# A change to a kernel

A Trainium2 kernel in Tile for eight cores. Each change is traced through the code before it is run; then its result is given, and at the end why.

## The inputs

From the reference program:

~~~python
kernel_name = 'mk_perceiver_d1_seqx_r4_216559'
~~~

The reference program's inputs, by name, type and shape, before any split over the cores:

~~~text
x: bfloat16 [1, 256, 512]
ctx_512: bfloat16 [1, 4096, 128]
L0_xattn_Wq: bfloat16 [2048, 512]
L0_xattn_w_kc_q: bfloat16 [16, 128, 384]
L0_xattn_w_kc_kv: bfloat16 [16, 128, 128]
L0_xattn_W_qr: bfloat16 [16, 384, 64]
L0_xattn_W_kr: bfloat16 [16, 128, 64]
L0_xattn_Wo: bfloat16 [512, 2048]
L0_attn_ln_w: bfloat16 [512]
L0_attn_ln_b: bfloat16 [512]
L0_attn_W_in: bfloat16 [512, 1536]
L0_attn_W_out: bfloat16 [512, 512]
L0_ffn_w1: bfloat16 [1408, 512]
L0_ffn_w2: bfloat16 [512, 1408]
L0_ffn_w3: bfloat16 [1408, 512]
~~~

## The kernel

This version passes the check below.

~~~python
from contextlib import ExitStack
import numpy as np
import ml_dtypes
from concourse import mybir
import concourse.bass as bass
from concourse.mybir import AluOpType as A, ActivationFunctionType as AF, AxisListType as AX, EngineType as ET
BF = mybir.dt.bfloat16
F32 = mybir.dt.float32
G8 = [list(range(8))]
ALLAX = ("core_a", "core_b", "hbm")
MAGIC = 12582912.0
EPS = 1e-5
SYNC = mybir.DependencyInfo(mybir.DependencyClass.Sync, mybir.DependencyReason.DATA)
def input_shard_spec():
    return {
        "ctx_512": (None, ALLAX, None),
        "L0_xattn_Wq": (ALLAX, None),
        "L0_xattn_w_kc_q": (ALLAX, None, None),
        "L0_xattn_w_kc_kv": (ALLAX, None, None),
        "L0_xattn_W_qr": (ALLAX, None, None),
        "L0_xattn_W_kr": (ALLAX, None, None),
        "L0_xattn_Wo": (None, ALLAX),
        "L0_ffn_w1": (ALLAX, None),
        "L0_ffn_w3": (ALLAX, None),
        "L0_ffn_w2": (None, ALLAX),
    }
def _tables():
    bf = ml_dtypes.bfloat16
    dim = 384
    inv = 1.0 / 10000.0 ** (np.arange(0, dim, 2, dtype=np.float64) / dim)
    inv = np.repeat(inv, 2)
    tok = np.array([2 * p + qt for qt in range(2) for p in range(128)], dtype=np.float64)
    ang = inv[:, None] * tok[None, :]
    cos, sin = np.cos(ang), np.sin(ang)
    sinp = np.concatenate([sin[192:], -sin[:192]], axis=0)
    qtab = np.stack([cos, sinp], axis=1).reshape(3, 128, 2, 256).transpose(1, 0, 2, 3)
    qtab = np.ascontiguousarray(qtab).reshape(128, 3 * 2 * 256).astype(bf)
    dim = 128
    inv = 1.0 / 10000.0 ** (np.arange(0, dim, 2, dtype=np.float64) / dim)
    inv = np.repeat(inv, 2)
    pos = np.arange(4096, dtype=np.float64)
    ang = pos[:, None] * inv[None, :]
    cos, sin = np.cos(ang), np.sin(ang)
    sins = np.concatenate([-sin[:, :64], sin[:, 64:]], axis=1)
    kvtab = np.stack([cos.reshape(8, 128, 4, 128), sins.reshape(8, 128, 4, 128)], axis=2)
    kvtab = np.ascontiguousarray(kvtab).reshape(8, 128, 1024).astype(bf)
    inv = 1.0 / 10000.0 ** (np.arange(0, 16, 2, dtype=np.float64) / 16)
    pos = np.arange(256, dtype=np.float64)
    ang = np.repeat(pos[:, None] * inv[None, :], 2, axis=1)
    C = np.ones((256, 2, 4, 32))
    C[..., :16] = np.cos(ang)[:, None, None, :]
    S = np.zeros((256, 2, 4, 16))
    sg = np.sin(ang) * np.tile([-1.0, 1.0], 8)[None, :]
    S[:] = sg[:, None, None, :]
    sc = 1.0 / np.sqrt(32.0)
    C[:, 0] *= sc
    S[:, 0] *= sc
    tab = np.concatenate([C.reshape(256, 256), S.reshape(256, 128)], axis=1)
    rtab = np.zeros((8, 128, 384), np.float32)
    for r in range(8):
        for g in range(4):
            rtab[r, 32 * g:32 * g + 32] = tab[32 * r:32 * r + 32]
    return qtab, kvtab, rtab.astype(np.float32)
def _consts():
    bf = ml_dtypes.bfloat16
    ident = np.eye(128, dtype=np.float32)
    sel = np.zeros((128, 2, 4, 32), np.float32)
    for r in range(8):
        for a in range(16):
            for qt in range(2):
                sel[16 * r + a, qt, :, 2 * a + qt] = 1.0
    i32 = np.tile(np.eye(32, dtype=np.float32), (4, 4))
    bones = np.kron(np.eye(4, dtype=np.float32), np.ones((32, 32), np.float32))
    return np.concatenate([ident, sel.reshape(128, 256), i32, bones], axis=1).astype(bf)
def kernel(tc, ins, outs):
    nc = tc.nc
    V, S, P, T = nc.vector, nc.scalar, nc.gpsimd, nc.tensor
    qtab_h, kvtab_h, rtab_h = _tables()
    cst_h = _consts()
    d_qtab = nc.inline_tensor(qtab_h, name="qtab")
    d_kvtab = nc.inline_tensor(kvtab_h, name="kvtab")
    d_rtab = nc.inline_tensor(rtab_h, name="rtab")
    d_cst = nc.inline_tensor(cst_h, name="cstb")
    x = ins["x"]
    ctx = ins["ctx_512"]
    Wq = ins["L0_xattn_Wq"]
    wkcq = ins["L0_xattn_w_kc_q"]
    wkckv = ins["L0_xattn_w_kc_kv"]
    Wqr = ins["L0_xattn_W_qr"]
    Wkr = ins["L0_xattn_W_kr"]
    Wo = ins["L0_xattn_Wo"]
    Win = ins["L0_attn_W_in"]
    Wout = ins["L0_attn_W_out"]
    lnw = ins["L0_attn_ln_w"]
    lnb = ins["L0_attn_ln_b"]
    w1, w2, w3 = ins["L0_ffn_w1"], ins["L0_ffn_w2"], ins["L0_ffn_w3"]
    out = outs[0]
    def mm(o, l, r, start=True, stop=True):
        return T.matmul(o, lhsT=l, rhs=r, start=start, stop=stop)
    with ExitStack() as stack, tc.sbuf_pool(name="sb", bufs=1) as sb, tc.sbuf_pool(name="wk", bufs=1) as wk, tc.manual_schedule():
        xt = sb.tile([128, 2, 512], BF, name="xt")
        kv = sb.tile([128, 4, 128], BF, name="kv")
        kvt = sb.tile([128, 2, 4, 128], BF, name="kvt")
        cst = sb.tile([128, 640], BF, name="cst")
        wqn = sb.tile([128, 2, 512], BF, name="wqn")
        wkr = sb.tile([128, 2, 64], BF, name="wkr")
        wkcq_t = sb.tile([128, 2, 384], BF, name="wkcq_t")
        qtab = sb.tile([128, 3, 2, 256], BF, name="qtab")
        wqr = sb.tile([128, 3, 2, 64], BF, name="wqr")
        wkv_t = sb.tile([128, 2, 128], BF, name="wkv_t")
        wo_t = sb.tile([128, 4, 256], BF, name="wo_t")
        xr4 = sb.tile([128, 512], BF, name="xr4")
        rtab = sb.tile([128, 384], F32, name="rtab")
        win = sb.tile([128, 4, 1536], BF, name="win")
        wout = sb.tile([128, 4, 512], BF, name="wout")
        lr = sb.tile([128, 2, 4], BF, name="lr")
        w1n = sb.tile([88, 2, 512], BF, name="w1n")
        w3n = sb.tile([88, 2, 512], BF, name="w3n")
        w2n = sb.tile([128, 4, 176], BF, name="w2n")
        late = {}
        nc.sync.dma_start(out=xt[:], in_=x[0].rearrange("(p i) d -> p i d", i=2))
        pid = nc.sync.partition_id()
        S.dma_start(out=kv[:], in_=ctx[0].rearrange("(p j) d -> p j d", j=4))
        S.dma_start(out=cst[:, 0:128], in_=d_cst[:, 0:128])
        nc.sync.dma_start(out=kvt[:].rearrange("p s j d -> p s (j d)"), in_=d_kvtab[bass.ds(pid, 1), :, :].rearrange("o p (s f) -> p (o s) f", s=2))
        nc.sync.dma_start(out=wqn[:], in_=Wq.rearrange("(h k) d -> k h d", h=2))
        nc.sync.dma_start(out=wkr[:], in_=Wkr.rearrange("h d r -> d h r"))
        for h in range(2):
            nc.sync.dma_start(out=wqr[:, :, h, :], in_=Wqr[h].rearrange("(c p) r -> p c r", p=128))
        nc.sync.dma_start(out=wkcq_t[:], in_=wkcq.rearrange("h k q -> k h q"))
        nc.sync.dma_start(out=qtab[:], in_=d_qtab[:, :].rearrange("p (c s f) -> p c s f", c=3, s=2))
        nc.sync.dma_start(out=w1n[:], in_=w1.rearrange("(i p) d -> p i d", p=88))
        nc.sync.dma_start(out=w3n[:], in_=w3.rearrange("(i p) d -> p i d", p=88))
        nc.sync.dma_start(out=w2n[:], in_=w2.rearrange("(j p) c -> p j c", p=128))
        ident = cst[:, 0:128]
        sel4 = cst[:, 128:384].rearrange("p (q c t) -> p q (c t)", q=2, c=4)
        i32x4 = cst[:, 384:512]
        bones = cst[:, 512:640]
        c512 = sb.tile([128, 1], BF, name="c512")
        V.memset(c512[:], 1.0 / 512.0)
        wmf = sb.tile([128, 2], F32, name="wmf")
        wmb = sb.tile([128, 2], BF, name="wmb")
        warm = sb.tile([128, 512], BF, name="warm")
        V.memset(warm[:], 0.0)
        onef = sb.tile([128, 128], F32, name="onef")
        V.memset(onef[:], 1.0)
        mhalf = sb.tile([128, 2], F32, name="mhalf")
        V.memset(mhalf[:], -0.5)
        magc = sb.tile([128, 2], F32, name="magc")
        V.memset(magc[:, 0:1], MAGIC)
        V.memset(magc[:, 1:2], -MAGIC)
        wst = sb.tile([128, 4], F32, name="wst")
        V.memset(wst[:], 0.0)
        kvr = sb.tile([128, 4, 130], BF, name="kvr")
        V.memset(kvr[:, :, 128:130], 1.0)
        par = sb.tile([128, 2, 514], BF, name="par")
        P4 = sb.tile([128, 128], F32, name="P4")
        kvTa = sb.tile([128, 256], BF, name="kvTa")
        kvTb = sb.tile([128, 256], BF, name="kvTb")
        KV = [sb.tile([128, 8, 260], BF, name=f"KV{i}") for i in range(2)]
        KT = [sb.tile([128, 8, 256], BF, name=f"KT{i}") for i in range(2)]
        xc = sb.tile([128, 2, 512], BF, name="xc")
        hT = sb.tile([128, 4, 2, 128], BF, name="hT")
        wqT = sb.tile([128, 4, 2, 128], BF, name="wqT")
        qkT = sb.tile([128, 2, 256], BF, name="qkT")
        W2 = sb.tile([128, 3, 2, 64], BF, name="W2")
        wkrT = sb.tile([128, 128], BF, name="wkrT")
        qT = sb.tile([128, 2, 256], BF, name="qT")
        RS = sb.tile([128, 256], F32, name="RS")
        D2 = sb.tile([128, 2, 128], F32, name="D2")
        qr = sb.tile([128, 256], BF, name="qr")
        M = sb.tile([128, 2, 512], BF, name="M")
        Mm = sb.tile([128, 2], BF, name="Mm")
        Q1 = sb.tile([128, 8, 4, 176], BF, name="Q1")
        Q3 = sb.tile([128, 8, 4, 176], BF, name="Q3")
        Q2 = sb.tile([128, 11, 512], BF, name="Q2")
        sn1 = sb.tile([128, 704], BF, name="sn1")
        sn3 = sb.tile([128, 704], BF, name="sn3")
        sA = sb.tile([128, 512], BF, name="sA")
        sB = sb.tile([48, 512], BF, name="sB")
        swb = sb.tile([128, 3], F32, name="swb")
        wp = sb.tile([128, 4, 1536], BF, name="wp")
        wop = sb.tile([128, 4, 512], BF, name="wop")
        wom = sb.tile([128, 4], BF, name="wom")
        bwr = sb.tile([128, 384], F32, name="bwr")
        lwT = sb.tile([128, 8], F32, name="lwT")
        brep = sb.tile([128, 4, 32], BF, name="brep")
        xcL = sb.tile([128, 128], F32, name="xcL")
        xcN = sb.tile([32, 512], BF, name="xcN")
        mux = sb.tile([128, 2], F32, name="mux")
        ctxN = sb.tile([128, 4, 128], BF, name="ctxN")
        ctxT = sb.tile([128, 4, 128], BF, name="ctxT")
        rden = sb.tile([128, 2, 2], F32, name="rden")
        recv = sb.tile([128, 2, 514], BF, name="recv")
        wsr = sb.tile([128, 8, 4], F32, name="wsr")
        KTR = sb.tile([128, 8, 128], BF, name="KTR")
        VR = sb.tile([128, 8, 128], BF, name="VR")
        fr = sb.tile([32, 8, 512], BF, name="fr")
        cc = stack.enter_context(tc.collective(
            replica_groups=G8, sems=17,
            shared_outs=[KT[0][:], KT[1][:], KV[0][:], KV[1][:], wsr[:], Q1[:], Q3[:], recv[:], KTR[:], VR[:], Q2[:], fr[:]]))
        incs = {}
        def send(k, dst, src, **kw):
            incs[k] = cc.remote_dma_broadcast_einops(dst, src, remote_sem=cc.sems[k], **kw)
        def wait(k, t):
            cc.wait_inc(cc.sems[k], incs[k], acquire=[t])
        px_ = stack.enter_context(tc.psum_pool(name="px", bufs=1))
        def X(shape, dt, nm):
            return px_.tile(shape, dt, name=nm, tag="X", bufs=2)
        def OA(shape, dt, nm):
            return px_.tile(shape, dt, name=nm, tag="OA", bufs=1)
        def OB(shape, dt, nm):
            return px_.tile(shape, dt, name=nm, tag="OB", bufs=1)
        def dummy(scr, n, cols=256):
            for _ in range(n):
                mm(scr[:, 0:cols], warm[:, 0:128], warm[:, 0:cols])
        with tc.psum_pool(name="ps", bufs=1) as ps:
            def SS(nm):
                return ps.tile([128, 2, 512], F32, name=nm, tag="S", bufs=2)
            def SB(nm):
                return ps.tile([128, 2, 1024], BF, name=nm, tag="S", bufs=2)
            scr = OA([128, 512], F32, "scr")
            dummy(scr, 8, 512)
            st = wk.tile([128, 6], F32, name="st")
            mv = wk.tile([128, 2], F32, name="mv")
            sx = wk.tile([128, 2], F32, name="sx")
            mu_1 = wk.tile([128, 1], F32, name="mu_1")
            jx = wk.tile([128, 512], BF, name="jx")
            vv = wk.tile([128, 2], F32, name="vv")
            rs = wk.tile([128, 2], F32, name="rs")
            S.copy(jx[:, 0:2], warm[:, 0:2])
            S.activation(jx[:], xt[:, 1, :], AF.Copy, accum_out=sx[:, 0:1])
            V.bn_stats(st[:], xt[:, 0, :])
            V.bn_aggr(mv[:], st[:])
            V.tensor_scalar(mu_1[:], sx[:, 0:1], 1.0 / 512.0, None, A.mult)
            V.tensor_scalar(xc[:, 0, :], xt[:, 0, :], mv[:, 0:1], None, A.subtract)
            V.tensor_scalar(xc[:, 1, :], xt[:, 1, :], mu_1[:], None, A.subtract)
            S.activation(jx[:], xc[:, 1, :], AF.Square, accum_out=sx[:, 1:2])
            kf = kvr[:, :, 0:128]
            t1 = wk.tile([128, 4, 128], BF, name="t1")
            t2 = wk.tile([128, 4, 128], BF, name="t2")
            V.tensor_tensor(t1[:], kv[:], kvt[:, 0], A.mult)
            V.tensor_tensor(t2[:, :, 0:64], kv[:, :, 64:128], kvt[:, 1, :, 0:64], A.mult)
            V.tensor_tensor(t2[:, :, 64:128], kv[:, :, 0:64], kvt[:, 1, :, 64:128], A.mult)
            ph = [SB("ph"), SB("ph")]
            for i in range(2):
                for c in range(4):
                    T.transpose(ph[i][:, 0, c * 128:(c + 1) * 128], xc[:, i, c * 128:(c + 1) * 128], ident)
            S.copy(hT[:, :, 0, :], ph[0][:, 0, 0:512].rearrange("p (c k) -> p c k", c=4))
            V.tensor_copy(hT[:, :, 1, :], ph[1][:, 0, 0:512].rearrange("p (c k) -> p c k", c=4))
            V.tensor_tensor(kf, t1[:], t2[:], A.add)
            V.tensor_scalar(vv[:, 0:1], mv[:, 1:2], EPS, None, A.add)
            V.tensor_scalar(vv[:, 1:2], sx[:, 1:2], 1.0 / 512.0, EPS, A.mult, A.add)
            P.tensor_tensor(rs[:], vv[:], mhalf[:], A.pow)
            P.tensor_copy(W2[0:64, 0:2], wqr[64:128, 1:3])
            P.tensor_copy(W2[0:64, 2], wqr[64:128, 0])
            P.tensor_copy(W2[64:128, 0], wqr[0:64, 2])
            P.tensor_copy(W2[64:128, 1:3], wqr[0:64, 0:2])
            for i in range(2):
                P.tensor_scalar(D2[:, i, :], ident, rs[:, i:i + 1], None, A.mult)
            pw = [OB([128, 512], BF, "pw0"), X([128, 512], BF, "pw1")]
            for h in range(2):
                for c in range(4):
                    T.transpose(pw[h][:, c * 128:(c + 1) * 128], wqn[:, h, c * 128:(c + 1) * 128], ident)
            S.copy(wqT[:, :, 0, :], pw[0][:].rearrange("p (c k) -> p c k", c=4))
            V.tensor_copy(wqT[:, :, 1, :], pw[1][:].rearrange("p (c k) -> p c k", c=4))
            ptr = X([128, 512], BF, "ptr")
            for j in range(4):
                T.transpose(ptr[:, j * 128:(j + 1) * 128], kvr[:, j, 0:128], ident)
            S.copy(kvTa[:], ptr[:, 0:256])
            S.copy(kvTb[:], ptr[:, 256:512])
            send(0, KT[0][:], kvTa[:], repeat="R p f -> S p R f")
            send(1, KV[0][:], kvr[:, 0:2, :].rearrange("p j d -> p (j d)"), repeat="R p f -> S p R f")
            send(2, KT[1][:], kvTb[:], repeat="R p f -> S p R f")
            send(3, KV[1][:], kvr[:, 2:4, :].rearrange("p j d -> p (j d)"), repeat="R p f -> S p R f")
            wait(0, KT[0][:])
            wait(1, KV[0][:])
            wait(2, KT[1][:])
            wait(3, KV[1][:])
            pq = [SS("pq0"), SS("pq1")]
            for h in range(2):
                for c in range(4):
                    mm(pq[h][:, 0, 0:256], wqT[:, c, h, :], hT[:, c, :, :], start=(c == 0), stop=(c == 3))
            V.tensor_copy(qkT[:, 0, :], pq[0][:, 0, 0:256])
            anchor = S.copy(qkT[:, 1, :], pq[1][:, 0, 0:256])
            qcs = []
            ps_ob = OB([128, 1, 512], F32, "pb2")
            def qbig(c, pb):
                for h in range(2):
                    mm(pb[:, 0, h * 256:(h + 1) * 256], wkcq_t[:, h, c * 128:(c + 1) * 128], qkT[:, h, :])
                qb = wk.tile([128, 2, 256], BF, name="qb", bufs=3)
                S.copy(qb[:].rearrange("p h q -> p (h q)"), pb[:, 0, :])
                qc = wk.tile([128, 2, 2, 256], BF, name="qc", bufs=3)
                for v in range(2):
                    eng = P if (c, v) == (0, 1) else V
                    eng.tensor_tensor(qc[:, v], qb[:], qtab[:, c, v:v + 1, :].broadcast_to([128, 2, 256]), A.mult)
                qcs.append(qc)
            pkt = X([128, 128], BF, "pkt")
            T.transpose(pkt[:], wkr[:].rearrange("p h r -> p (h r)"), ident)
            V.tensor_copy(wkrT[:], pkt[:])
            qbig(0, SS("pb0"))
            qbig(1, SS("pb1"))
            qbig(2, ps_ob)
            dummy(scr, 5)
            prs = X([128, 256], F32, "prs")
            pqr = X([128, 256], F32, "pqr")
            order = [(0, 0), (1, 0), (1, 1), None, (2, 0), (0, 1), (2, 1)]
            for cv in order:
                if cv is None:
                    mm(prs[:], onef[:], D2[:].rearrange("p i f -> p (i f)"))
                    S.copy(RS[:], prs[:])
                    continue
                c, v = cv
                for h in range(2):
                    mm(pqr[64 * h:64 * h + 64, :], (wqr, W2)[v][:, c, h, :], qcs[c][:, v, h, :], start=(c == 0 and v == 0), stop=(c == 2 and v == 1))
            V.tensor_tensor(qr[:], pqr[:], RS[:], A.mult)
            jw = wk.tile([128, 1024], BF, name="qo", bufs=2)
            dummy(scr, 2)
            pqt = [SS("pqt0"), SS("pqt1")]
            for h in range(2):
                mm(pqt[h][:, 0, 0:256], wkrT[64 * h:64 * h + 64, :], qr[64 * h:64 * h + 64, :])
            V.tensor_copy(qT[:, 0, :], pqt[0][:, 0, 0:256])
            S.copy(qT[:, 1, :], pqt[1][:, 0, 0:256])
            S.activation(jw[0:88, :], w1n[:].rearrange("p i d -> p (i d)"), AF.Abs, accum_out=wst[0:88, 0:1])
            dummy(scr, 2)
            def later(out_, in_):
                i = nc.sync.dma_start(out=out_, in_=in_)
                tc.add_manual_dep(i.ins, anchor.ins.name, SYNC, reason="after kv")
                return i
            for c in range(4):
                later(xr4[32 * c:32 * c + 32, :], x[0, bass.ds(pid * 32, 32), :])
            later(wo_t[:], Wo.rearrange("(j p) c -> p j c", p=128))
            later(wkv_t[:], wkckv.rearrange("h k d -> k h d"))
            later(wout[:], Wout.rearrange("(j p) f -> p j f", p=128))
            later(lr[:, 0, :], lnw.rearrange("(p b) -> p b", b=4))
            later(lr[:, 1, :], lnb.rearrange("(p b) -> p b", b=4))
            later(cst[:, 128:640], d_cst[:, 128:640])
            later(win[:], Win.rearrange("(p b) n -> p b n", b=4))
            later(rtab[:], d_rtab[bass.ds(pid, 1), :, :].rearrange("o p f -> (o p) f"))
            po = [OA([128, 2, 256], F32, "poA"), OB([128, 2, 256], F32, "poB")]
            def scores(g):
                t, r = g // 8, g % 8
                s_ = SS("s_")
                for l in range(2):
                    mm(s_[:, l, :], KT[t][:, r, l * 128:(l + 1) * 128], qT[:].rearrange("p h q -> p (h q)"))
                pp = wk.tile([128, 2, 512], BF, name="pp", bufs=4)
                S.activation(pp[:], s_[:], AF.Exp)
                return pp
            def av(g, pp):
                t, r = g // 8, g % 8
                for l in range(2):
                    for k in range(4):
                        mm(po[k // 2][:, k % 2, 0:129], pp[:, l, k * 128:(k + 1) * 128],
                           KV[t][:, r, l * 130:l * 130 + 129], start=(g == 0 and l == 0 and k % 2 == 0), stop=(g == 15 and l == 1 and k % 2 == 1))
            isw = wk.tile([128, 3], F32, name="isw")
            def wsum_a():
                V.tensor_reduce(wst[0:88, 1:2], w3n[:].rearrange("p i d -> p (i d)"), AX.X, A.add, apply_absolute_value=True)
                V.tensor_reduce(wst[:, 2:3], w2n[:].rearrange("p j c -> p (j c)"), AX.X, A.add, apply_absolute_value=True)
                send(4, wsr[:], wst[:], repeat="R p f -> S p R f")
                wait(4, wsr[:])
            def wsum_b():
                wsum = late["ws"]
                pwx = X([128, 3], F32, "pwx")
                mm(pwx[:], onef[:], wsum[:])
                V.tensor_scalar(swb[:], pwx[:], 1.0 / (1408.0 * 512.0), EPS, A.mult, A.max)
                V.reciprocal(isw[:], swb[:])
            def M_m():
                pwm = X([128, 2], F32, "pwm")
                for h in range(2):
                    for j in range(4):
                        mm(pwm[:, h:h + 1], wo_t[:, j, h * 128:(h + 1) * 128], c512[:], start=(j == 0), stop=(j == 3))
                V.tensor_copy(wmf[:], pwm[:])
                V.tensor_copy(wmb[:], wmf[:])
            def M_a(h):
                pw_ = X([128, 512], BF, "pw_")
                for j in range(4):
                    T.transpose(pw_[:, j * 128:(j + 1) * 128], wo_t[:, j, h * 128:(h + 1) * 128], ident)
                woT = wk.tile([128, 512], BF, name="woT", bufs=2)
                V.tensor_scalar(woT[:], pw_[:], wmf[:, h:h + 1], None, A.subtract)
                late["woT", h] = woT
            def M_b(h):
                pm = X([128, 512], F32, "pm")
                mm(pm[:], wkv_t[:, h, :], late["woT", h][:])
                V.tensor_copy(M[:, h, :], pm[:])
            def M_c():
                pmm = X([128, 2], F32, "pmm")
                for h in range(2):
                    mm(pmm[:, h:h + 1], wkv_t[:, h, :], wmb[:, h:h + 1])
                V.tensor_copy(Mm[:], pmm[:])
            def quant(wn, k, np_):
                n = wn.shape[1] * wn.shape[2]
                wf = wn[:].rearrange("p i d -> p (i d)")
                qo = wk.tile([128, 1024], BF, name="qo", bufs=2)
                V.tensor_scalar(qo[0:np_, 0:n], wf, isw[0:np_, k:k + 1], 192.0, A.mult, A.add)
                V.tensor_scalar(qo[0:np_, 0:n], qo[0:np_, 0:n], 191.0, 193.0, A.max, A.min)
                late["qo", k] = qo
            def q13(k, sn, Qd, sem):
                qo = late["qo", k]
                px = X([128, 4, 176], BF, "px")
                for i in range(2):
                    for b in range(4):
                        T.transpose(px[:, b, 88 * i:88 * i + 88], qo[0:88, i * 512 + b:(i + 1) * 512:4], ident[0:88, 0:88])
                V.tensor_scalar(sn[:], px[:].rearrange("p c f -> p (c f)"), 192.0, None, A.subtract)
                send(sem, Qd[:].rearrange("p r b f -> p r (b f)"), sn[:], repeat="R p f -> S p R f")
            def w2t():
                qo = late["qo", 2]
                px = X([128, 512], BF, "pxa")
                px2 = X([48, 512], BF, "pxb")
                for j in range(4):
                    T.transpose(px[:, j * 128:(j + 1) * 128], qo[:, j * 176:j * 176 + 128], ident)
                for j in range(4):
                    T.transpose(px2[:, j * 128:(j + 1) * 128], qo[:, j * 176 + 128:j * 176 + 176], ident)
                V.tensor_scalar(sA[:], px[:], 192.0, None, A.subtract)
                V.tensor_scalar(sB[:], px2[:], 192.0, None, A.subtract)
            def rope(src, c0, dst, ns, rr=None, bias=None, o=None, V=V, mid=None):
                o = c0 if o is None else o
                n = 128 * ns
                ka = wk.tile([128, 256], F32, name="ka", bufs=2)
                kb = wk.tile([128, 8, 8, 2], F32, name="kb", bufs=2)
                s0 = src[:, o:o + n]
                sv = s0.rearrange("p (s i w) -> p s i w", s=4 * ns, w=2)
                tv = rtab[:, 256 + c0 // 2:256 + c0 // 2 + n // 2].rearrange("p (s i w) -> p s i w", s=4 * ns, w=2)
                V.tensor_tensor(ka[:, 0:n], s0, rtab[:, c0:c0 + n], A.mult)
                V.tensor_tensor(kb[:, 0:4 * ns, :, 0], sv[:, :, 0:8, 1], tv[:, :, :, 0], A.mult)
                V.tensor_tensor(kb[:, 0:4 * ns, :, 1], sv[:, :, 0:8, 0], tv[:, :, :, 1], A.mult)
                kav = ka[:, 0:n].rearrange("p (s f) -> p s f", s=4 * ns)
                if rr is None:
                    dv = dst.rearrange("p (s f) -> p s f", s=4 * ns)
                    V.tensor_tensor(dv[:, :, 0:16], kav[:, :, 0:16], kb[:, 0:4 * ns].rearrange("p s i w -> p s (i w)"), A.add)
                    V.tensor_copy(dv[:, :, 16:32], kav[:, :, 16:32])
                else:
                    if mid:
                        mid()
                    V.tensor_tensor(kav[:, :, 0:16], kav[:, :, 0:16], kb[:, 0:4 * ns].rearrange("p s i w -> p s (i w)"), A.add)
                    V.scalar_tensor_tensor(dst, ka[:, 0:n], rr, bias, A.mult, A.add)
            def win_a():
                V.tensor_copy(lwT[:].rearrange("p (s b) -> p s b", s=2), lr[:])
                V.tensor_copy(brep[:], lr[:, 1, :].unsqueeze(2).broadcast_to([128, 4, 32]))
            def win_b():
                pbw = X([128, 384], F32, "pbw")
                for b in range(4):
                    for g in range(4):
                        mm(pbw[32 * g:32 * g + 32, :].rearrange("p (s h f) -> p s h f", s=3, h=4), brep[:, b, :],
                           win[:, b, :].rearrange("p (s h g f) -> p s h g f", s=3, h=4, g=4)[:, :, :, g, :], start=(b == 0), stop=(b == 3))
                bws = wk.tile([128, 384], F32, name="bws")
                V.tensor_copy(bws[:], pbw[:])
                rope(bws, 0, bwr[:, 0:256], 2, V=P)
                P.tensor_copy(bwr[:, 256:384], bws[:, 256:384])
            def win_c(b):
                V.tensor_scalar(wp[:, b, :], win[:, b, :], lwT[:, b:b + 1], None, A.mult)
            def side_x():
                st2 = wk.tile([128, 6], F32, name="st2")
                V.bn_stats(st2[:], xr4[:])
                V.bn_aggr(mux[:], st2[:])
                for c in range(4):
                    sl = slice(32 * c, 32 * c + 32)
                    V.tensor_scalar(xcL[sl, :], xr4[sl, c * 128:(c + 1) * 128], mux[sl, 0:1], None, A.subtract)
                V.tensor_scalar(xcN[:], xr4[0:32, :], mux[0:32, 0:1], None, A.subtract)
            def side_wout():
                sm = wk.tile([128, 4], F32, name="sm_")
                jk = wk.tile([128, 1024], BF, name="qa", bufs=1)
                for b in range(4):
                    V.tensor_scalar(jk[:, (b % 2) * 512:(b % 2) * 512 + 512], wout[:, b, :], 0.0, 0.0, A.add, A.add, accum_out=sm[:, b:b + 1])
                nmw = wk.tile([128, 4], F32, name="nmw")
                V.tensor_scalar(nmw[:], sm[:], 1.0 / 512.0, None, A.mult)
                V.tensor_copy(wom[:], nmw[:])
                for b in range(4):
                    P.tensor_scalar(wop[:, b, :], wout[:, b, :], nmw[:, b:b + 1], None, A.subtract)
            def wsum_r():
                wsum = wk.tile([128, 3], F32, name="wsum")
                V.tensor_reduce(wsum[:], wsr[:, :, 0:3].rearrange("p r f -> p f r"), AX.X, A.add)
                late["ws"] = wsum
            sides = {0: [wsum_a], 2: [side_x, lambda: P.tensor_copy(P4[:], i32x4)], 3: [wsum_r, M_m, wsum_b],
                     4: [lambda: quant(w1n, 0, 88), lambda: M_a(0)], 5: [lambda: M_a(1), lambda: quant(w3n, 1, 88)],
                     6: [lambda: q13(0, sn1, Q1, 5), lambda: M_b(0)], 7: [lambda: M_b(1), side_wout], 8: [lambda: q13(1, sn3, Q3, 6), M_c],
                     9: [win_a] + [lambda b=b: win_c(b) for b in range(4)],
                     10: [lambda: quant(w2n, 2, 128)]}
            pps = [scores(0), scores(1)]
            dummy(po[0][:].rearrange("p q f -> p (q f)"), 4)
            for g in range(16):
                if g + 2 < 16:
                    pps.append(scores(g + 2))
                av(g, pps[g])
                for f in sides.get(g, []):
                    f()
            def project(po, pM, first):
                for h in range(2):
                    V.reciprocal(rden[:, h, :], po[h][:, :, 128])
                for qt in range(2):
                    S.activation(ctxN[:, 2 * qt, :], po[0][:, qt, 0:128], AF.Copy, scale=rden[:, 0, qt:qt + 1])
                    V.tensor_scalar(ctxN[:, 2 * qt + 1, :], po[1][:, qt, 0:128], rden[:, 1, qt:qt + 1], None, A.mult)
                pct = [X([128, 256], BF, "pct0"), X([128, 256], BF, "pct1")]
                for qt in range(2):
                    for h in range(2):
                        T.transpose(pct[qt][:, h * 128:(h + 1) * 128], ctxN[:, 2 * qt + h, :], ident)
                if first:
                    rcl = wk.tile([128, 4], F32, name="rcl")
                    req = wk.tile([128, 4], BF, name="req")
                    rqs = wk.tile([128, 1], F32, name="rqs")
                    rdv = rden[:].rearrange("p h q -> p (h q)")
                    V.tensor_scalar(rcl[:], rdv, 1e-28, 1e24, A.max, A.min)
                    V.scalar_tensor_tensor(req[:], rcl[:], 1.0, rdv, A.mult, A.is_equal, accum_out=rqs[:])
                V.tensor_copy(ctxT[:, 0:2, :].rearrange("p k d -> p (k d)"), pct[0][:])
                S.copy(ctxT[:, 2:4, :].rearrange("p k d -> p (k d)"), pct[1][:])
                pM = pM()
                pmn = X([128, 4], F32, "pmn")
                for qt in range(2):
                    for h in range(2):
                        mm(pM[qt], ctxT[:, 2 * qt + h, :], M[:, h, :], start=(h == 0), stop=(h == 1))
                    for h in range(2):
                        mm(pmn[:, qt:qt + 1], ctxT[:, 2 * qt + h, :], Mm[:, h:h + 1], start=(h == 0), stop=(h == 1))
                if first:
                    pfl = pmn[:, 2:3]
                    mm(pfl, onef[:], rqs[:])
                V.tensor_copy(par[:, 0, 0:512], pM[0])
                S.copy(par[:, 1, 0:512], pM[1])
                V.tensor_copy(par[:, :, 512], pmn[:, 0:2])
                if first:
                    V.tensor_scalar(par[:, :, 513], pfl.broadcast_to([128, 2]), 511.5, None, A.is_lt)
            def rescale(po):
                mxp = wk.tile([128, 4, 8], F32, name="mxp")
                nmx = wk.tile([128, 4], F32, name="nmx")
                for h in range(2):
                    for qt in range(2):
                        k = 2 * h + qt
                        for t in range(2):
                            for r in range(0, 8, 2):
                                sm = X([128, 512], F32, "sm")
                                mm(sm[:], qT[:, h, qt * 128:qt * 128 + 128], KT[t][:, r:r + 2, :])
                                V.tensor_reduce(mxp[:, k, 4 * t + r // 2:4 * t + r // 2 + 1], sm[:], AX.X, A.max)
                        V.tensor_reduce(nmx[:, k:k + 1], mxp[:, k, :], AX.X, A.max, negate=True)
                for h in range(2):
                    for qt in range(2):
                        k = 2 * h + qt
                        for t in range(2):
                            for r in range(8):
                                sm = X([128, 256], F32, "sm")
                                mm(sm[:], qT[:, h, qt * 128:qt * 128 + 128], KT[t][:, r, :])
                                pn = wk.tile([128, 256], BF, name="pn", bufs=2)
                                S.activation(pn[:], sm[:], AF.Exp, bias=nmx[:, k:k + 1])
                                ptp = X([128, 256], BF, "ptp")
                                for l in range(2):
                                    T.transpose(ptp[:, l * 128:l * 128 + 128], pn[:, l * 128:l * 128 + 128], ident)
                                ptq = wk.tile([128, 256], BF, name="ptq", bufs=2)
                                V.tensor_copy(ptq[:], ptp[:])
                                for l in range(2):
                                    mm(po[h][:, qt, 0:129], ptq[:, l * 128:l * 128 + 128], KV[t][:, r, l * 130:l * 130 + 129],
                                       start=(qt == 0 and t == 0 and r == 0 and l == 0), stop=(qt == 1 and t == 1 and r == 7 and l == 1))
            project(po, lambda: [SS("pM0")[:, 0, :], SS("pM1")[:, 0, :]], True)
            send(7, recv[:], par[:], rearrange="R (S a) q f -> S (R a) q f")
            wait(7, recv[:])
            win_b()
            w2t()
            R1 = OB([128, 512], F32, "R1")
            mm(R1[:], i32x4[0:32, :], xcN[:], start=True, stop=False)
            px_scr = OA([128, 512], F32, "pxs")
            dummy(px_scr, 2)
        with tc.psum_pool(name="pt", bufs=1, reuse_waits="tile") as pt:
            def B(tag, shape, dt, nm):
                return pt.tile(shape, dt, name=nm, tag=tag, bufs=1)
            def LT(nm):
                return X([128, 130], F32, nm)
            fli = sb.tile([1, 1], mybir.dt.int32, name="fli")
            def tail(first, R1):
                scr = B("D", [128, 512], F32, "scr2")
                L1 = LT("L1")
                for qt in range(2):
                    mm(L1[:, 128:130], sel4[:, qt, :], recv[:, qt, 512:514], start=(qt == 0), stop=(qt == 1))
                for c in range(4):
                    for qt in range(2):
                        mm(L1[32 * c:32 * c + 32, 0:128], sel4[:, qt, 0:32], recv[:, qt, c * 128:(c + 1) * 128], start=(qt == 0), stop=(qt == 1))
                for qt in range(2):
                    mm(R1[:], sel4[:, qt, :], recv[:, qt, 0:512], start=False, stop=(qt == 1))
                Yb = wk.tile([128, 128], BF, name="Yb")
                V.tensor_tensor(Yb[:].rearrange("p (b f) -> p f b", b=4), L1[:, 0:128].rearrange("p (f b) -> p f b", b=4), xcL[:].rearrange("p (f b) -> p f b", b=4), A.add)
                YT = wk.tile([128, 4, 32], BF, name="YT")
                V.transpose(YT[:].rearrange("p b t -> p (b t)"), Yb[:])
                L1s = wk.tile([128, 130], F32, name="L1s")
                jq = wk.tile([128, 512], BF, name="jq")
                ss1 = wk.tile([128, 1], F32, name="ss1")
                S.activation(jq[:], R1[:], AF.Square, accum_out=ss1[:])
                S.copy(L1s[:], L1[:])
                v2 = wk.tile([128, 2], F32, name="v2")
                rr = sb.tile([128, 2], F32, name="rr")
                pK = OA([128, 128], F32, "pK")
                pVQ = B("A", [128, 2, 128], F32, "pVQ")
                for s, dst in ((1, pK[:]), (2, pVQ[:, 1, :]), (0, pVQ[:, 0, :])):
                    for b in range(4):
                        for g in range(4):
                            mm(dst[32 * g:32 * g + 32, :].rearrange("p (h f) -> p h f", h=4), YT[:, b, :],
                               wp[:, b, s * 512:(s + 1) * 512].rearrange("p (h g f) -> p h g f", h=4, g=4)[:, :, g, :], start=(b == 0), stop=(b == 3))
                kf2 = wk.tile([128, 128], BF, name="kf2")
                def rr0():
                    V.tensor_scalar(v2[:, 0:1], ss1[:], (1.0 + EPS) / 512.0, EPS * EPS, A.mult, A.add)
                    P.tensor_tensor(rr[:, 0:1], v2[:, 0:1], mhalf[:, 0:1], A.pow)
                rope(pK, 128, kf2[:], 1, rr[:, 0:1], bwr[:, 128:256], 0, mid=rr0)
                KTs = sb.tile([128, 128], BF, name="KTs")
                V.transpose(KTs[:], kf2[:])
                Vs = sb.tile([128, 128], BF, name="Vs")
                Vf = wk.tile([128, 128], F32, name="Vf")
                S.activation(Vf[:], pVQ[:, 1, :], AF.Copy, scale=rr[:, 0:1])
                send(8 if first else 14, KTR[:], KTs[:], repeat="R p f -> S p R f")
                P.tensor_tensor(Vs[:], Vf[:], bwr[:, 256:384], A.add)
                send(9 if first else 15, VR[:], Vs[:], repeat="R (u a) f -> S (R a) u f", sizes={"a": 16})
                qf = wk.tile([128, 128], BF, name="qf")
                rope(pVQ[:, 0, :], 0, qf[:], 1, rr[:, 0:1], bwr[:, 0:128], 0)
                qTs = wk.tile([128, 128], BF, name="qTs")
                V.transpose(qTs[:], qf[:])
                if first:
                    send(10, Q2[:, 0:8, :], sA[:], repeat="R (u a) f -> S (R a) u f", sizes={"a": 16})
                    send(11, Q2[:, 8:11, :], sB[:], repeat="R (u a) f -> S (R a) u f", sizes={"a": 16})
                wait(8 if first else 14, KTR[:])
                wait(9 if first else 15, VR[:])
                if first:
                    wait(5, Q1[:])
                    wait(6, Q3[:])
                    wait(10, Q2[:, 0:8, :])
                    wait(11, Q2[:, 8:11, :])
                xrc = sb.tile([128, 128], F32, name="xrc")
                xrh = sb.tile([128, 128], BF, name="xrh")
                xrl = sb.tile([128, 128], BF, name="xrl")
                rx1 = wk.tile([128, 1], F32, name="rx1")
                x1c = wk.tile([128, 128], F32, name="x1c")
                mu1 = wk.tile([128, 1], F32, name="mu1")
                P.tensor_tensor(x1c[:], L1s[:, 0:128], xcL[:], A.add)
                P.tensor_tensor(mu1[:], L1s[:, 128:129], mux[:, 0:1], A.add)
                V.tensor_scalar(v2[:, 1:2], ss1[:], 1.0 / 512.0, EPS, A.mult, A.add)
                P.tensor_tensor(rr[:, 1:2], v2[:, 1:2], mhalf[:, 0:1], A.pow)
                if first:
                    P.tensor_copy(fli[:], L1s[0:1, 129:130])
                P.tensor_scalar(rx1[:], rr[:, 1:2], 1.0, None, A.add)
                P.tensor_scalar(xrc[:], x1c[:], rx1[:], None, A.mult)
                P.tensor_copy(xrh[:], xrc[:])
                P.tensor_tensor(xrl[:], xrc[:], xrh[:], A.subtract)
                dummy(scr, 10)
                nm = wk.tile([128, 4], F32, name="nm")
                den = wk.tile([128, 4], F32, name="den")
                Pn = wk.tile([128, 4, 256], BF, name="Pn")
                pS = [B("B", [128, 256], F32, "pS0"), B("C", [128, 256], F32, "pS1"), OB([128, 256], F32, "pS2"), OA([128, 256], F32, "pS3")]
                for hh in range(4):
                    for g in range(4):
                        sl = slice(32 * g, 32 * g + 32)
                        mm(pS[hh][sl, :].rearrange("p (r t) -> p r t", r=8), qTs[sl, 32 * hh:32 * hh + 32], KTR[sl, :, 32 * hh:32 * hh + 32])
                for hh in range(4):
                    V.tensor_reduce(nm[:, hh:hh + 1], pS[hh][:], AX.X, A.max, negate=True)
                    S.activation(Pn[:, hh, :].rearrange("p (i r a) -> p r i a", i=2, r=8), pS[hh][:].rearrange("p (r i a) -> p r i a", r=8, i=2), AF.Exp, bias=nm[:, hh:hh + 1], accum_out=den[:, hh:hh + 1])
                R2 = [B("A", [128, 256], F32, "R2a"), B("D", [128, 256], F32, "R2b")]
                def r2_init(lh, cs):
                    for c in cs:
                        for ch in range(4):
                            mm(R2[c // 2][32 * ch:32 * ch + 32, (c % 2) * 128:(c % 2) * 128 + 128], ident[:, 32 * c:32 * c + 32], (xrh, xrl)[lh][:],
                               start=(c % 2 == 0 and lh == 0), stop=False)
                PTs = wk.tile([128, 4, 2, 128], BF, name="PTs")
                rd = wk.tile([128, 4], F32, name="rd")
                Dq = wk.tile([128, 4, 32], BF, name="Dq")
                RDs = wk.tile([128, 128], F32, name="RDs")
                pP = [X([128, 2, 2, 128], BF, "pP0"), B("B", [128, 2, 2, 128], BF, "pP1")]
                dummy(R2[1], 3)
                for hh in range(4):
                    for i in range(2):
                        T.transpose(pP[hh % 2][:, hh // 2, i, :], Pn[:, hh, i * 128:(i + 1) * 128], ident)
                    (lambda: dummy(R2[1], 1), lambda: dummy(R2[1], 1), lambda: r2_init(0, (0, 1)), lambda: r2_init(0, (2, 3)))[hh]()
                    if hh == 3:
                        V.reciprocal(rd[:], den[:])
                    V.tensor_copy(PTs[:, hh], pP[hh % 2][:, hh // 2])
                V.tensor_tensor(Dq[:], i32x4[:, 0:32].unsqueeze(1).broadcast_to([128, 4, 32]), rd[:].unsqueeze(2).broadcast_to([128, 4, 32]), A.mult)
                pC = B("C", [128, 128], F32, "pC")
                pRD = LT("pRD")
                for hh in range(4):
                    for i in range(2):
                        for g in range(4):
                            mm(pC[32 * g:32 * g + 32, 32 * hh:32 * hh + 32], VR[:, 2 * g + i, 32 * hh:32 * hh + 32], PTs[:, hh, i, 32 * g:32 * g + 32], start=(i == 0), stop=(i == 1))
                mm(pRD[:, 0:128], bones, Dq[:].rearrange("p h q -> p (h q)"))
                V.tensor_copy(RDs[:], pRD[:, 0:128])
                r2_init(1, range(4))
                c2T = wk.tile([128, 4, 32], BF, name="c2T")
                V.tensor_tensor(c2T[:].rearrange("p h q -> p (h q)"), pC[:], RDs[:], A.mult)
                L2 = LT("L2")
                for hh in range(4):
                    for c in range(4):
                        mm(L2[32 * c:32 * c + 32, 128:129], c2T[:, hh, :], wom[:, hh:hh + 1], start=(hh == 0), stop=(hh == 3))
                for hh in range(4):
                    for c in range(4):
                        mm(L2[32 * c:32 * c + 32, 0:128], c2T[:, hh, :], wop[:, hh, c * 128:(c + 1) * 128], start=(hh == 0), stop=(hh == 3))
                for w in range(2):
                    for hh in range(4):
                        for c in range(4):
                            mm(R2[w][32 * c:32 * c + 32, :], c2T[:, hh, :], wop[:, hh, w * 256:(w + 1) * 256], start=False, stop=(hh == 3))
                x2c = wk.tile([128, 128], F32, name="x2c")
                V.tensor_tensor(x2c[:], L2[:, 0:128], xrc[:], A.add)
                amx = wk.tile([128, 2], F32, name="amx")
                ss2 = wk.tile([128, 2], F32, name="ss2")
                jq2 = wk.tile([128, 512], BF, name="jq2")
                V.tensor_reduce(amx[:, 0:1], R2[0][:], AX.X, A.max, apply_absolute_value=True)
                V.tensor_scalar(amx[:, 0:1], amx[:, 0:1], EPS * EPS ** 0.5, None, A.max)
                S.activation(jq2[:, 0:256], R2[0][:], AF.Square, accum_out=ss2[:, 0:1])
                V.tensor_reduce(amx[:, 1:2], R2[1][:], AX.X, A.max, apply_absolute_value=True)
                S.activation(jq2[:, 256:512], R2[1][:], AF.Square, accum_out=ss2[:, 1:2])
                am_ = wk.tile([128, 1], F32, name="am_")
                V.tensor_scalar(am_[:], amx[:, 0:1], amx[:, 1:2], None, A.max)
                rc = wk.tile([128, 1], F32, name="rc")
                V.reciprocal(rc[:], am_[:])
                tq = wk.tile([128, 128], F32, name="tq")
                V.tensor_scalar(tq[:], x2c[:], rc[:], 127.0, A.mult, A.mult)
                vs2 = wk.tile([128, 1], F32, name="vs2")
                V.tensor_scalar(vs2[:], ss2[:, 0:1], ss2[:, 1:2], 1.0 / 512.0, A.add, A.mult)
                xq = wk.tile([128, 128], BF, name="xq")
                V.tensor_scalar(xq[:].rearrange("p (b f) -> p f b", b=4), tq[:].rearrange("p (f b) -> p f b", b=4), MAGIC, MAGIC, A.add, A.subtract)
                vs3 = wk.tile([128, 1], F32, name="vs3")
                V.tensor_scalar(vs3[:], vs2[:], EPS, None, A.add)
                rs2 = wk.tile([128, 1], F32, name="rs2")
                P.tensor_tensor(rs2[:], vs3[:], mhalf[:, 0:1], A.pow)
                xqT = wk.tile([128, 4, 32], BF, name="xqT")
                V.transpose(xqT[:].rearrange("p b t -> p (b t)"), xq[:])
                scr = OA([128, 512], F32, "scr3")
                dummy(scr, 6)
                pA = [OA([128, 192], F32, "pA0"), B("B", [128, 160], F32, "pA1")]
                pB = [OB([128, 192], F32, "pB0"), B("A", [128, 160], F32, "pB1")]
                UU = ((0, 6), (6, 11))
                for pz, Qz, u0, u1 in ((pA[0], Q1, 0, 6), (pA[1], Q1, 6, 11), (pB[0], Q3, 0, 6), (pB[1], Q3, 6, 11)):
                    for b in range(4):
                        for g in range(4):
                            mm(pz[32 * g:32 * g + 32, :].rearrange("p (u s a) -> p u s a", u=u1 - u0, s=2), xqT[:, b, :],
                               Qz[:, 2 * g:2 * g + 2, b, 16 * u0:16 * u1].rearrange("p s (u a) -> p u s a", a=16), start=(b == 0), stop=(b == 3))
                am1 = wk.tile([128, 1], F32, name="am1")
                V.tensor_scalar(am1[:], am_[:], rs2[:], EPS, A.mult, A.max)
                hsa = wk.tile([128, 1], F32, name="hsa")
                V.tensor_scalar(hsa[:], swb[:, 0:1], am1[:], 0.5 / 127.0, A.mult, A.mult)
                x2f = wk.tile([128, 128], F32, name="x2f")
                sb_ = wk.tile([128, 1], F32, name="sb_")
                V.tensor_scalar(sb_[:], swb[:, 1:2], am1[:], 1.0 / 127.0, A.mult, A.mult)
                mu2 = wk.tile([128, 1], F32, name="mu2")
                V.tensor_tensor(mu2[:], mu1[:], L2[:, 128:129], A.add)
                kk = wk.tile([128, 1], F32, name="kk")
                V.tensor_tensor(kk[:], hsa[:], sb_[:], A.mult)
                ik = wk.tile([128, 1], F32, name="ik")
                V.reciprocal(ik[:], kk[:])
                ek = wk.tile([128, 1], F32, name="ek")
                P.tensor_scalar(ek[:], ik[:], EPS / 127.0, None, A.mult)
                kw = wk.tile([128, 1], F32, name="kw")
                P.tensor_tensor(kw[:], kk[:], swb[:, 2:3], A.mult)
                P.tensor_scalar(x2f[:], x2c[:], mu2[:], None, A.add)
                th = wk.tile([128, 352], F32, name="th")
                ab = wk.tile([128, 352], F32, name="ab")
                ub = wk.tile([128, 352], F32, name="ub")
                ah = wk.tile([128, 2], F32, name="ah")
                SL = [slice(32 * u0, 32 * u1) for u0, u1 in UU]
                for w in range(2):
                    S.activation(th[:, SL[w]], pA[w][:], AF.Tanh, scale=hsa[:])
                for w in range(2):
                    V.scalar_tensor_tensor(ab[:, SL[w]], th[:, SL[w]], 1.0, pA[w][:], A.add, A.mult)
                for w in range(2):
                    V.tensor_tensor(ub[:, SL[w]], ab[:, SL[w]], pB[w][:], A.mult)
                for w in range(2):
                    V.tensor_reduce(ah[:, w:w + 1], ub[:, SL[w]], AX.X, A.max, apply_absolute_value=True)
                ah4 = wk.tile([128, 2, 4], F32, name="ah4")
                V.tensor_tensor(ah4[:], ah[:].unsqueeze(2).broadcast_to([128, 2, 4]),
                                bones.rearrange("p (g t) -> p g t", g=4)[:, :, 0].unsqueeze(1).broadcast_to([128, 2, 4]), A.mult)
                pmx = B("C", [128, 8], F32, "pmx")
                scr = B("D", [128, 512], F32, "scr4")
                dummy(scr, 9)
                mm(pmx[:], P4[:], ah4[:].rearrange("p w g -> p (w g)"))
                j8 = wk.tile([128, 8], F32, name="j8")
                km = wk.tile([128, 1], F32, name="km")
                V.tensor_scalar(j8[:], pmx[:], 1.0 / 127.0, ek[:], A.mult, A.max, accum_out=km[:])
                s2 = wk.tile([128, 1], F32, name="s2")
                V.reciprocal(s2[:], km[:])
                hqT = wk.tile([128, 11, 32], BF, name="hqT")
                sh = wk.tile([128, 1], F32, name="sh")
                P.tensor_tensor(sh[:], km[:], kw[:], A.mult)
                pO = LT("pO")
                dummy(scr, 5)
                tq2 = th
                hq = wk.tile([128, 352], BF, name="hq")
                V.tensor_scalar(tq2[:, 0:224], ub[:, 0:224], s2[:], MAGIC, A.mult, A.add)
                S.activation(tq2[:, 224:352], ub[:, 224:352], AF.Identity, bias=magc[:, 0:1], scale=s2[:])
                V.tensor_scalar(hq[:, 0:224], tq2[:, 0:224], MAGIC, None, A.subtract)
                S.activation(hq[:, 224:352], tq2[:, 224:352], AF.Identity, bias=magc[:, 1:2], scale=1.0)
                for u0, u1 in ((0, 7), (7, 11)):
                    sl = slice(32 * u0, 32 * u1)
                    V.transpose(hqT[:, u0:u1, :].rearrange("p u t -> p (u t)"), hq[:, sl])
                    for u in range(u0, u1):
                        for c in range(4):
                            mm(pO[32 * c:32 * c + 32, 0:128], hqT[:, u, :], Q2[:, u, c * 128:(c + 1) * 128], start=(u == 0), stop=(u == 10))
                fo = sb.tile([128, 128], BF, name="fo")
                V.scalar_tensor_tensor(fo[:], pO[:, 0:128], sh[:], x2f[:], A.mult, A.add)
                send(12 if first else 16, fr[:].rearrange("t r (c f) -> t r c f", c=4), fo[:], repeat="R (c t) f -> S t R c f", sizes={"c": 4})
                wait(12 if first else 16, fr[:])
            tail(True, R1)
            unsafe = nc.values_load(fli[:], min_val=0, max_val=8)
            with tc.If(unsafe > 0):
                po = [OA([128, 2, 256], F32, "poA"), OB([128, 2, 256], F32, "poB")]
                rescale(po)
                project(po, lambda: [B("A", [128, 512], F32, "pM0")[:], B("B", [128, 512], F32, "pM1")[:]], False)
                send(13, recv[:], par[:], rearrange="R (S a) q f -> S (R a) q f")
                wait(13, recv[:])
                R1 = OB([128, 512], F32, "R1")
                mm(R1[:], i32x4[0:32, :], xcN[:], start=True, stop=False)
                tail(False, R1)
            nc.sync.dma_start(out=out[0].rearrange("(r t) f -> t r f", r=8), in_=fr[:])
~~~

## The check

Each version is built for the chip and then run in the instruction-level simulator with its race detector on. The run must end, and the outputs must be finite and agree with the reference within bounds. A version can fail by a data race, a semaphore race, a deadlock, NaN or inf, wrong values, a read of memory that it has not written, or a refusal by the build. The simulator fills memory that was never written with NaN and refuses most reads of bytes that still belong to an earlier tile. Tile gives a tile its slot at its first write; tiles of one tag take their slots in the order in which the code first writes them, while other ready work may be reordered; a deadlock over slots is found when the kernel is built.

## Change 1, to the kernel above

~~~diff
--- before.py
+++ after.py
@@ -516,7 +516,7 @@
                 S.copy(par[:, 1, 0:512], pM[1])
                 V.tensor_copy(par[:, :, 512], pmn[:, 0:2])
                 if first:
-                    V.tensor_scalar(par[:, :, 513], pfl.broadcast_to([128, 2]), 511.5, None, A.is_lt)
+                    V.tensor_scalar(par[:, :, 513], pfl.broadcast_to([128, 2]), 600.0, None, A.is_lt)
             def rescale(po):
                 mxp = wk.tile([128, 4, 8], F32, name="mxp")
                 nmx = wk.tile([128, 4], F32, name="nmx")
~~~

### Trace

1. The diff has one hunk. In `project`, under `if first`, the compare constant in `V.tensor_scalar(par[:, :, 513], pfl.broadcast_to([128, 2]), 511.5, None, A.is_lt)` becomes 600.0. It touches column 513 of `par`, and through it `recv`, `L1`, `fli` and the `tc.If`. Shapes, tags, banks, operands and semaphore numbers are unchanged.

2. What is compared? `req` holds 0 or 1 per entry of `rcl` [128,4], and `accum_out=rqs` gives at most 4 per partition. `mm(pfl, onef[:], rqs[:])` sums 128 partitions, so at most 512. Against 511.5 a healthy core gets 0; against 600 every core gets 1.0. The flag is now always set.

3. What reaches `fli`? `sel` has ones at `[16r+a, qt, :, 2a+qt]`. For token row 0, a=0 and qt=0, so eight partitions contribute 1 each and `L1[0,129]` = 8. `P.tensor_copy(fli[:], L1s[0:1, 129:130])` yields 8, and `values_load(..., min_val=0, max_val=8)` still covers it. All eight cores compute 8, so all enter the If; no core waits alone on 13 to 16.

4. The finding so far: the fallback runs always. The question becomes whether it gives the same answer legally. `rescale` maxima: for each k=2h+qt, index `4*t + r//2` runs 0..3 for t=0 and 4..7 for t=1, filling all 8 columns of `mxp`. Each `sm` is [128,512] F32, one bank. `nmx` is the negated maximum, used as the Exp bias: a shifted softmax, equal to the first pass after division.

5. `rescale` products: `pn` [128,256] is transposed in two 128 blocks to `ptp`, copied to `ptq`, and multiplied with `KV[t][:, r, l*130:l*130+129]`, whose column 128 is ones. Is the accumulation sound with two qt halves in one bank? `start` is true only at qt=0,t=0,r=0,l=0. The Trainium skill's PSUM page says that clears bits for the bank, and that later matmuls overwrite where the bit is clear, so qt=1's first write overwrites and the rest add. Layout `po[h][:, qt]` equals `po[k // 2][:, k % 2]` of the main loop.

6. Slots: `sm` and `ptp` alternate on X with two slots; `sm` ends at Exp, `ptp` at its copy. Neither is held across a later allocation. `poA`/`poB` take OA/OB after the tail's last tiles there (`pA0`, `pB0`). `pM0`,`pM1` use A and B of pool `pt`. The build saw this same code before.

7. Inputs surviving to the branch: `KT`, `KV`, `qT`, `M`, `Mm`, `xcN`, `xcL`, `mux`, `wp`, `wop`, `wom`, `swb`, `Q1`, `Q3`, `Q2` have no writer in `tail`. `par[:, :, 513]` keeps its 1.0 from the first pass, so the second `send(13, ...)` reads written bytes. `tail(False)` skips sends 10 and 11 and waits 5, 6, 10, 11, whose data is already there.

8. Does core A's send 13 overwrite `recv` on core B while B reads it? A's `par` comes from matmuls behind the `pS` matmuls that read `KTR`, so behind A's wait 8. B's `KTs` needs `rr`, from `ss1`, from `R1`; the `L1` reads are earlier on PE, where matmuls complete in order. So B's reads precede B's send 8.

9. `KTR` and `VR`: A's send 14 and 15 need wait 13, hence B's new `par`, computed by PE after B's `pS` and `pC` matmuls. Those reads are done.

10. `fr`: send 16 rewrites what send 12 wrote. Each core's `wait(12, fr[:])` stands before the If, and send 16 lies behind wait 13, 14 and 15 from all peers. The only reader, the final `nc.sync.dma_start`, comes after the If. The engine on which `wait_inc` runs is not printed, so this edge is the least visible one. Semaphores 13 to 16 are each used once, so no stale count can meet them.

11. Weighing: the constant forces a longer path, which recomputes the same attention with a max shift, then repeats the tail; values stay finite (exponent at most 0, denominator at least about 1). No certain fault appears. The riskiest access is the second remote write into `recv`, closed by `rope(pK, 128, kf2[:], 1, rr[:, 0:1], ...)` feeding send 8; second is `fr`, resting on `wait(12 ...)`. The forecast is a pass, slower than before.

Verdict before the run: it passes the check (chance of passing: 79 in 100).

### Result

The version failed with a data race.

~~~text
concourse.bass_interp.WorkerRaceCondition: Worker process crashed during simulation: 1 (exit code 1), 2 (exit code 1), 3 (exit code 1), 4 (exit code 1), 5 (exit code 1), 6 (exit code 1), 7 (exit code 1), 8 (exit code 1)
Worker 1 raised bass_rust.RaceCondition: Multi-core race on fr_197: prior op issued by core 2, current op issued by core 2 (detected on core 0)
WRITE(fr_197) without proper synchronization with prior op WRITE(fr_197) that updates collective_12_88 to 10, but this WRITE only waited on collective_12_88 >= 0.
Prior Instruction I-1316 :  PL RemoteDMABroadcastHostgenTriggerAnt wait:S[DVE_88]>=141 out=[dt.bfloat16@fr_197_set:[[4096, 32], [1, 4096]]] in=[dt.bfloat16@fo_1314_set:[[128, 128], [1, 128]]] contiguous_bytes=256 remote_sem=113 remote_sem_name=collective_12_88 local_sem_update=SyncUpdate(sync_type='semaphore', id=131, ant_name='DMAHOSTGEN1_88', update_mode='sem-add-imm', update_value=16, update_reg=None) src_stride_d=0 src_stride_i=8388608 src_stride_j=262144 dst_stride_s=1024 dst_stride_i=256 dst_stride_j=262144 dim_i=4 dim_j=32 dst_shared=False cce=0 cce_dtype=0 replica_group_size=8 port_pee [cut]
Current Instruction I-2707 :  PL RemoteDMABroadcastHostgenTriggerAnt wait:S[DVE_88]>=307 out=[dt.bfloat16@fr_197_set:[[4096, 32], [1, 4096]]] in=[dt.bfloat16@fo_2705_set:[[128, 128], [1, 128]]] contiguous_bytes=256 remote_sem=117 remote_sem_name=collective_16_88 local_sem_update=SyncUpdate(sync_type='semaphore', id=131, ant_name='DMAHOSTGEN1_88', update_mode='sem-add-imm', update_value=16, update_reg=None) src_stride_d=0 src_stride_i=8388608 src_stride_j=262144 dst_stride_s=1024 dst_stride_i=256 dst_stride_j=262144 dim_i=4 dim_j=32 dst_shared=False cce=0 cce_dtype=0 replica_group_size=8 port_p [cut]
Prior Instruction Traceback:
File "kernel.py", line 789, in kernel
tail(True, R1)
File "kernel.py", line 787, in tail
[cut]
~~~

## Trying a fix

The message says that core 2's send 16 (I-2707) writes `fr` on core 0 without being ordered after core 2's own send 12 (I-1316), which raises `collective_12_88` there. The 600.0 makes the flag 8, so the If runs and `fr` is written twice. `wait(12, fr[:])` executes nothing: it holds only core 0's later accesses to `fr`, and sends 13, 14 and 15 touch none. Core 2 can thus pass its waits 13 to 15 although core 0 never waited for count 12. Core 0 has to wait for send 12 before it sends something that core 2's send 16 needs. Blocking the collective at wait 12 puts this before send 13. `recv`, `KTR` and `VR` already have readers of the first write ahead of sends 8 and 13.

~~~diff
--- before.py
+++ after.py
@@ -203,6 +203,6 @@
         def send(k, dst, src, **kw):
             incs[k] = cc.remote_dma_broadcast_einops(dst, src, remote_sem=cc.sems[k], **kw)
-        def wait(k, t):
-            cc.wait_inc(cc.sems[k], incs[k], acquire=[t])
+        def wait(k, t, **kw):
+            cc.wait_inc(cc.sems[k], incs[k], acquire=[t], **kw)
         px_ = stack.enter_context(tc.psum_pool(name="px", bufs=1))
         def X(shape, dt, nm):
@@ -786,5 +786,5 @@
                 V.scalar_tensor_tensor(fo[:], pO[:, 0:128], sh[:], x2f[:], A.mult, A.add)
                 send(12 if first else 16, fr[:].rearrange("t r (c f) -> t r c f", c=4), fo[:], repeat="R (c t) f -> S t R c f", sizes={"c": 4})
-                wait(12 if first else 16, fr[:])
+                wait(12 if first else 16, fr[:], block_collective=first)
             tail(True, R1)
             unsafe = nc.values_load(fli[:], min_val=0, max_val=8)
~~~

Each core's Pool now waits for count 12 before its send 13, and every send 16 follows wait 13 for all eight senders, so both writes into `fr` are ordered on each receiver. No deadlock is expected: every core issues send 12 before that wait, and nothing in it depends on a peer's wait 12. The count stays the same and no space is added. The remaining risk is a fault in the fallback that this race hid, or a clash of the blocking wait with the If. Chance of passing: 83 in 100.

The patched version passed the check.

The pass confirms that holding sends 13 to 16 behind count 12 orders the two writes; the patched version was not run on a chip. The patch cures the fault and keeps 600.0. The price is that Pool waits for count 12 before the If. A blocking wait at the head of the arm, before send 13, should serve too.

## Why change 1 failed

The deciding rule is a settled tool fact: by default `wait_inc` executes nothing; it binds this core's later accesses to the acquired buffer and does not by itself hold its sends of other buffers. `wait(12, fr[:])` therefore needs a local access to act, and the one reader of `fr` is the final `nc.sync.dma_start` after the If. Before the change the compare with 511.5 kept a healthy core's flag at 0, so `fr` was written once and that reader's wait was enough.

On a chip the first small write would very likely have landed long before the whole rescale and second tail end (not run), so only the checker objects.

The trace in hindsight. Step 10 reached the right buffer and closed it wrongly: "Each core's `wait(12, fr[:])` stands before the If". It took position in the program for an executed wait. It even noted that the engine of `wait_inc` is not printed, and step 11 still rested `fr` on `wait(12 ...)`.

The printed code offered a contrast. `recv` is read by the `L1` and `R1` matmuls, `KTR` by `pS` and `VR` by `pC`, so counts 7, 8 and 9 are really consumed before the buffers are rewritten. `fr` has no reader before send 16, as step 10 itself says in placing its only reader after the If. The question to ask was which instruction consumes count 12.

Step 6's "The build saw this same code before" is sound for slots, whose deadlocks the build finds, but it says nothing about running the arm. Step 7 is wrong that `Q2` has no writer in `tail`: sends 10 and 11 write it in the first `tail`. That slip is harmless, since the second `tail` skips them, as the step itself says. Steps 2 and 3 were right that the arm is now entered.

To carry over. When a change makes a rarely taken arm run, find for each buffer that peers push into twice an executed access or blocking wait on the receiver that consumes the first push's count, and a signal after it on which the sender's second push depends. A default `wait_inc` with no local access in between does not by itself order the two pushes.
